# A change to a kernel

A Trainium2 kernel in raw Bass. Each change is traced through the code before it is run; then its result is given, and at the end why.

## The inputs

From the reference program:

~~~python
kernel_name = 'mk_adaln_ffn_d2_seqx_r8_21e392'
~~~

The reference program's inputs, by name, type and shape:

~~~text
x: float32 [128, 32, 512]
cond_128: float32 [128, 128]
fside_S_0: float32 [32]
L0_cond_weight: float32 [32, 8, 9]
L0_cond_c_weight: float32 [32, 128]
L0_ffn_W_base: float32 [512, 512]
L0_ffn_b_base: float32 [512]
L0_ffn_W_router: float32 [8, 512]
L0_ffn_A: float32 [8, 16, 512]
L0_ffn_B: float32 [8, 512, 16]
L1_cond_W0: float32 [128, 128]
L1_cond_b0: float32 [128]
L1_cond_W1: float32 [128, 128]
L1_cond_b1: float32 [128]
L1_cond_W2: float32 [128, 8]
L1_cond_b2: float32 [8]
L1_cond_weight: float32 [8, 32, 32, 1]
L1_cond_bias_k: float32 [8, 32]
L1_ffn_W_base: float32 [512, 512]
L1_ffn_b_base: float32 [512]
L1_ffn_W_router: float32 [8, 512]
L1_ffn_A: float32 [8, 16, 512]
L1_ffn_B: float32 [8, 512, 16]
~~~

## The kernel

This version passes the check below. Parts that the changes do not touch are left out, as marked.

~~~python
import numpy as np
import concourse.bass as bass
from concourse import mybir
from contextlib import ExitStack
F32 = mybir.dt.float32
F32R = mybir.dt.float32r
U32 = mybir.dt.uint32
ALU = mybir.AluOpType
ACT = mybir.ActivationFunctionType
AX = mybir.AxisListType
P = 128
N, C, D = 128, 32, 512
SPT = P // C
TILES = N // SPT
TAPS, GROUPS = 9, 4
PH = 16
NB = D // PH
CG = C // GROUPS
REACH = PH // 2
PAIRS = GROUPS // 2
XCOLS = GROUPS + PAIRS
QUART = 4
KT = D // P
assert NB * SPT == P and CG * PH == P and PH == QUART * KT
E, R = 8, 16
ER = E * R
AR = ER + E
SCALING = 2.0
LORA = SCALING / 2
ATT = 2 * N + 2 * E
FIRST_KS, LAST_KS = slice(0, 2), slice(2, 4)
HI, LO = 0, 1
DH = D // 2
OUT = slice(AR, AR + DH)
SPLITS = [(HI, HI), (HI, LO), (LO, HI)]
LAST = TILES - 1
LOOP_FROM = 3
UNROLL = 3
MOVES = QUART * SPT
ROUNDS = (TILES - 2 - LOOP_FROM) // UNROLL
assert LOOP_FROM + ROUNDS * UNROLL == TILES - 2
LINKS = [4, 5]
IOTA = slice(AR + DH, AR + DH + 2 * E)
EQUAL = slice(IOTA.stop, IOTA.stop + 2 * E)
WEIGHED = slice(EQUAL.stop, EQUAL.stop + 2 * E)
PACK = {"condT": N, "cw": C, "W0": P, "W1": P, "W2": E, "side": C, "b0": 1, "b1": 1,
        "b2": E, "ident": P, "iota": E, "own": SPT * E}
def build(nc, d):
    ctx = ExitStack()
    with ctx:
        def sb(name, shape, dt=F32):
            return ctx.enter_context(nc.sbuf_tensor(name, shape, dt))
        def bank(name):
            return ctx.enter_context(nc.psum_tensor(name, [P, 512], F32))
        def sem(name):
            return ctx.enter_context(nc.semaphore(name))
        conv_w = sb("conv_w", [P, XCOLS, P])
        wa_raw = [sb(f"wa_raw{y}", [P, KT, AR + DH]) for y in range(2)]
        wb_raw = [sb(f"wb_raw{y}", [P, KT, DH]) for y in range(2)]
        lb_raw = [sb(f"lb_raw{y}", [P, D]) for y in range(2)]
        wa = [sb(f"wa{y}", [P, 2, KT, AR + DH], F32R) for y in range(2)]
        wb = [sb(f"wb{y}", [P, 2, KT, DH], F32R) for y in range(2)]
        lb_w = [sb(f"lb_w{y}", [P, 2, D], F32R) for y in range(2)]
        bias = [sb(f"bias{y}", [P, D]) for y in range(2)]
        pack = sb("pack", [P, sum(PACK.values())])
        at = dict(zip(PACK, np.cumsum([0, *PACK.values()])))
        condT, cw_sb, w0_sb, w1_sb, w2_sb, side_sb, b0_sb, b1_sb, b2_sb, ident, iota, own = (
            pack[:, int(at[k]):int(at[k]) + n] for k, n in PACK.items())
        some_cond = sb("some_cond", [P, 2, P])
        some_bias = sb("some_bias", [P, 3, C])
        conv_bias = sb("conv_bias", [P, TILES, C])
        hid = sb("hid", [P, 2, N])
        att_m = sb("att_m", [P, SPT, E])
        att_mT = sb("att_mT", [SPT * E, N])
        kern_sb = sb("kern_sb", [SPT * E, C * C])
# ... lines 76 to 83 left out
        x_first = sb("x_first", [P, XCOLS, P])
# ... lines 85 to 88 left out
        y0 = sb("y0", [P, D])
# ... lines 90 to 106 left out
        hw = [sb(f"hw{y}", [P, ER]) for y in range(2)]
        hwT = [[sb(f"hwT{y}_{p}", [P, P], F32R) for p in range(2)] for y in range(2)]
        ps_conv, ps_t0 = bank("ps_conv"), bank("ps_t0")
        ps_mix = ctx.enter_context(nc.psum_tensor("ps_mix", [P, 2, 512], F32))
        ps_out = [ctx.enter_context(nc.psum_tensor(f"ps_out{y}", [P, 2, 512], F32)) for y in range(2)]
        att = ps_mix[:, 1, ATT:ATT + 4 * E].rearrange("p (a e) -> p a e", e=E)
        att_s = ps_mix[:, 1, ATT + 4 * E:ATT + 4 * E + 4]
        ps_hwT = [ps_out[0][:, 1, 0:P], ps_t0[:, 0:P]]
        l_wa, l_wb, l_lb, l_bias = ([sem(f"l_{n}{y}") for y in range(2)] for n in ("wa", "wb", "lb", "bias"))
        l_conv, l_pack, l_kern = sem("l_conv"), sem("l_pack"), sem("l_kern")
        bias_stored, l_bias_conv = sem("bias_stored"), sem("l_bias_conv")
        y_stored, y_loaded = sem("y_stored"), sem("y_loaded")
        x_loaded, tok_loaded, stored = sem("x_loaded"), sem("tok_loaded"), sem("stored")
        y0_half, moved = sem("y0_half"), sem("moved")
        wa_hi, wa_lo, wb_hi, wb_lo, lb_hi, lb_lo = (
            [sem(f"{n}{y}") for y in range(2)] for n in ("wa_hi", "wa_lo", "wb_hi", "wb_lo", "lb_hi", "lb_lo"))
        zeros_ready, ones_ready = sem("zeros_ready"), sem("ones_ready")
        cond_ready, cb_mm, cb_ready = sem("cond_ready"), sem("cb_mm"), sem("cb_ready")
        mlp_mm, mlp_act, mlp_dve = sem("mlp_mm"), sem("mlp_act"), sem("mlp_dve")
        mixk_mm, mixb_ready, mix_zero = sem("mixk_mm"), sem("mixb_ready"), sem("mix_zero")
        k_summed, sums_mm, sums_ready = sem("k_summed"), sem("sums_mm"), sem("sums_ready")
        mix_nat_ready, mix_stored, mix_loaded = sem("mix_nat_ready"), sem("mix_stored"), sem("mix_loaded")
        mix_first = sem("mix_first")
        names = ["xb", "conv", "y0", "x1", "x1b", "mix", "passed", "bb", "out"]
        s = {n: sem("s_" + n) for n in names}
# ... lines 132 to 134 left out
        last_half, bias_added = sem("last_half"), sem("bias_added")
        def need(eng, semaphore, value):
            if isinstance(value, int) and value <= 0:
                return
            eng.wait_ge(semaphore, value)
        def stages(eng, step):
            def at(t):
                step(t, lambda k: 0 <= t + k < TILES)
            for t in range(2, LOOP_FROM):
                at(t)
            with eng.Fori(0, ROUNDS) as i:
                t = i * UNROLL + LOOP_FROM
                for j in range(UNROLL):
                    step(t + j, lambda k: True)
            at(LAST - 1)
        def out_banks(y, t):
            return ps_out[0] if isinstance(t, int) and t == LAST else ps_out[y]
        def features(y, t, part):
            return yT[0][part] if isinstance(t, int) and t == LAST else yT[y][part]
        def by_sample(t):
            return y_raw[:, :].rearrange("p (n k c) -> p n k c", n=SPT, c=C)
        def by_part(part):
            return yT[0][part][:, :, :].rearrange("p k (n c) -> p n k c", c=C)
        def first_move(q, n):
            return (y_first[q * NB:(q + 1) * NB, :, n * C:(n + 1) * C],
                    y0_first[n * NB:(n + 1) * NB, q * P:(q + 1) * P].rearrange("p (k c) -> p k c", c=C))
        def mixed():
            return ps_mix[:, 0, :].rearrange("p (k t) -> p k t", t=P)
        def mixing(t):
            return mix[:, bass.ds(t * SPT, SPT), :].rearrange("p a b -> p (a b)")
        def mixing_half(q):
            return mix_nat[:, q * 512:(q + 1) * 512], (ps_mix[:, 0, :], ps_out[1][:, 1, :])[q]
        block = ctx.enter_context(nc.Block())
        @block.sync
        def _(sp):
            def load_x(t):
                need(sp, s["conv"], t)
                sp.dma_start(x_raw[:, :, :], d["x_phase"][t]).then_inc(x_loaded, 16)
            def store_y(t):
                sp.wait_ge(s["y0"], t + 1)
                sp.dma_start(d["y_scratch"][t].rearrange("q p x -> p q x"),
                             y0[:, :].rearrange("p (q x) -> p q x", q=QUART)).then_inc(y_stored, 16)
            def load_y(t):
                sp.wait_ge(y_stored, t * 16)
                sp.dma_start(y_raw[:, :], d["y_scratch"][t].rearrange("q (b n) x -> (q b) (n x)", n=SPT)
                             ).then_inc(y_loaded, 16)
            def load_weights(y):
                sp.dma_start(wa_raw[y][:, :, :], d[f"wa{y}"]).then_inc(l_wa[y], 16)
                sp.dma_start(wb_raw[y][:, :, :], d[f"wb{y}"]).then_inc(l_wb[y], 16)
            def load_tok(t):
                need(sp, s["xb"], t)
                sp.dma_start(x_tok[:, :], d["x_tok"][t]).then_inc(tok_loaded, 16)
            sp.dma_start(conv_w[:, :, :], d["conv_w"]).then_inc(l_conv, 16)
            sp.dma_start(x_first[:, :, :], d["x_phase"][0]).then_inc(x_loaded, 16)
            sp.dma_start(pack[:, :], d["pack"]).then_inc(l_pack, 16)
            sp.wait_ge(x_loaded, 16)
            sp.dma_start(x_raw[:, :, :], d["x_phase"][1]).then_inc(x_loaded, 16)
            load_weights(0)
            sp.dma_start(lb_raw[0][:, :], d["lb0"]).then_inc(l_lb[0], 16)
            sp.dma_start(kern_sb[:, :], d["kern"]).then_inc(l_kern, 16)
            sp.dma_start(bk_sb[:, :], d["bk"]).then_inc(l_kern, 16)
            load_tok(0)
            sp.dma_start(bias[0][:, :], d["bias0"]).then_inc(l_bias[0], 16)
            sp.wait_ge(cb_ready, 1)
            sp.dma_start(d["bias_scratch"], some_bias[:, 2, :]).then_inc(bias_stored, 16)
            store_y(1)
            load_weights(1)
            load_y(1)
            sp.wait_ge(bias_stored, 16)
            for n in range(SPT):
                sp.dma_start(conv_bias[n::SPT, :, :],
                             d["bias_scratch"][n::SPT, :].unsqueeze(0).to_broadcast([NB, TILES, C])
                             ).then_inc(l_bias_conv, 16)
            sp.dma_start(lb_raw[1][:, :], d["lb1"]).then_inc(l_lb[1], 16)
            sp.dma_start(bias[1][:, :], d["bias1"]).then_inc(l_bias[1], 16)
            load_x(2)
            load_tok(1)
            sp.wait_ge(mix_zero, 1)
            sp.wait_ge(mix_nat_ready, 2)
            for n in range(SPT):
                sp.dma_start(mix[n * C:(n + 1) * C, n, :],
                             mix_nat[n:n + 1, :].rearrange("p (i o) -> p i o", o=C)).then_inc(mix_first, 16)
            sp.dma_start(d["scratch"], mix_nat[:, :]).then_inc(mix_stored, 16)
            sp.wait_ge(mix_stored, 16)
            for j in range(SPT):
                sp.dma_start(mix[j * C:(j + 1) * C, SPT + j::SPT, :],
                             d["scratch"][SPT + j::SPT, :].rearrange("t (i o) -> i t o", o=C)).then_inc(mix_loaded, 16)
            def store(t, result=res):
                sp.wait_ge(s["out"], t + 1)
                sp.dma_start(d["out"][t], result[:, :]).then_inc(stored, 16)
            def step(t, has):
                if has(2):
                    load_x(t + 2)
                load_tok(t + 1)
                if has(-2):
                    store(t - 2)
                if has(2):
                    store_y(t + 2)
                    load_y(t + 2)
            store_y(2)
            load_y(2)
            load_x(3)
            load_tok(2)
            store_y(3)
            load_y(3)
            stages(sp, step)
            store(LAST - 2)
            store(LAST - 1)
            for half in range(2):
                sp.wait_ge(s["out"], LAST + 1 + half)
                sp.dma_start(d["out"][LAST][:, half * DH:(half + 1) * DH],
                             res_last[:, half * DH:(half + 1) * DH]).then_inc(stored, 16)
            sp.wait_ge(stored, 16 * (TILES + 1))
        @block.tensor
        def _(pe):
            mm = nc.tensor.matmul
            def conv(t):
                first = isinstance(t, int) and t == 0
                if first:
                    pe.wait_ge(l_conv, 16)
                x = x_first if first else x_raw
                need(pe, s["y0"], t)
                pe.wait_ge(x_loaded, 16 * (t + 1))
                for g in range(GROUPS):
                    mm(ps_conv[:, g * P:(g + 1) * P], x[:, g, :], conv_w[:, g, :], start=(g == 0), stop=False,
                       skip_group_check=True)
                for pair in range(PAIRS):
                    out = ps_conv[:, 2 * pair * P:2 * (pair + 1) * P].rearrange("p (g x) -> p g x", g=2)
                    last = mm(out[:, :, P // 2:], x[:, GROUPS + pair, :],
                              conv_w[:, GROUPS + pair, :].rearrange("p (g x) -> p g x", g=2),
                              start=False, stop=True, skip_group_check=True)
                last.then_inc(s["conv"], 1)
            def first_product_0():
                pe.wait_ge(l_wa[0], 16)
                pe.wait_ge(moved, MOVES)
                for k in range(KT):
                    last = mm(ps_out[0][:, 0, 0:AR + DH], y_first[:, k, :], wa_raw[0][:, k, :],
                              start=(k == 0), stop=(k == KT - 1), skip_group_check=True)
                last.then_inc(s["ar"][0], 1)
            def second_product_0():
                pe.wait_ge(l_wb[0], 16)
                for k in range(KT):
                    last = mm(ps_out[0][:, 1, OUT], y_first[:, k, :], wb_raw[0][:, k, :],
                              start=(k == 0), stop=False, skip_group_check=True)
                last.then_inc(s["base"][0], 1)
            def first_product(y, t, before_low=None):
                opens = isinstance(t, int) and t == 1 - y
                if opens:
                    pe.wait_ge(wa_hi[y], 2)
                    if y == 1:
                        pe.wait_ge(mix_nat_ready, 2)
                if not (y == 1 and isinstance(t, int) and t == LAST):
                    need(pe, s["x1"] if y == 0 else s["out"], t)
                pe.wait_ge(s["yh"][y], t + y)
                for n, (dp, wp) in enumerate(SPLITS):
                    if wp == LO and opens:
                        pe.wait_ge(wa_lo[y], 2)
                    if dp == LO:
                        if before_low:
                            before_low()
                        pe.wait_ge(s["yl"][y], t + y)
                    for k in range(KT):
                        last = mm(out_banks(y, t)[:, 0, 0:AR + DH], features(y, t, dp)[:, k, :], wa[y][:, wp, k, :],
                                  start=(n == 0 and k == 0), stop=(n == len(SPLITS) - 1 and k == KT - 1),
                                  skip_group_check=True)
                last.then_inc(s["ar"][y], 1)
            def second_product(y, t):
                if isinstance(t, int) and t == 1 - y:
                    pe.wait_ge(wb_hi[y], 1)
                    pe.wait_ge(wb_lo[y], 1)
                for n, (dp, wp) in enumerate(SPLITS):
                    for k in range(KT):
                        last = mm(out_banks(y, t)[:, 1, OUT], features(y, t, dp)[:, k, :], wb[y][:, wp, k, :],
                                  start=(n == 0 and k == 0), stop=False, skip_group_check=True)
                last.then_inc(s["base"][y], 1)
            def turn_hw(y, t):
                pe.wait_ge(s["hw"][y], t + 1)
                if y == 1 and isinstance(t, int) and t == 0:
                    pe.wait_ge(sums_ready, 2)
                mm(ps_hwT[y], hw[y][:, :], ident, is_transpose=True, start=(y == 1), stop=True,
                   skip_group_check=True).then_inc(s["hwt"][y], 1)
            def b_product(y, t):
                if isinstance(t, int) and t == 0:
                    pe.wait_ge(lb_hi[y], 1)
                    pe.wait_ge(lb_lo[y], 1)
                pe.wait_ge(s["hwh"][y], t + 1)
                for half in range(2):
                    for n, (dp, wp) in enumerate(SPLITS):
                        if half == 0 and dp == LO:
                            pe.wait_ge(s["hwl"][y], t + 1)
                        last = mm(out_banks(y, t)[:, half, OUT], hwT[y][dp][:, :],
                                  lb_w[y][:, wp, half * DH:(half + 1) * DH],
                                  start=False, stop=(n == len(SPLITS) - 1), skip_group_check=True)
                    if half == 0 and y == 1 and isinstance(t, int) and t == LAST:
                        last.then_inc(last_half, 1)
                last.then_inc(s["b"][y], 1)
            def mix_product(t):
                need(pe, s["yl"][1], t)
                pe.wait_ge(s["x1"], t + 1)
                if isinstance(t, int) and t < 2:
                    pe.wait_ge(mix_first if t == 0 else mix_loaded, 16 * SPT)
                for k in range(KT):
                    last = mm(ps_mix[:, 0, k * P:(k + 1) * P], x1[:, k * P:(k + 1) * P], mixing(t), start=True, stop=True)
                last.then_inc(s["mix"], 1)
            def keep_busy(count):
                pe.wait_ge(zeros_ready, 1)
                for _ in range(count):
                    mm(ps_out[0][:, 0, :], zeros[:, 0:P], zeros[:, :], start=True, stop=True)
            keep_busy(9)
            conv(0)
            pe.wait_ge(l_pack, 16)
            mm(ps_mix[:, 1, 0:N], w0_sb, condT, start=True, stop=True).then_inc(mlp_mm, 1)
            pe.wait_ge(cond_ready, 2)
            for n, cond in enumerate((some_cond[:, 0, :], some_cond[:, 1, :], condT)):
                last = mm(ps_mix[:, 0, n * C:(n + 1) * C], cond, cw_sb, start=True, stop=True)
            last.then_inc(cb_mm, 1)
            pe.wait_ge(mlp_act, 1)
            mm(ps_mix[:, 1, N:2 * N], w1_sb, hid[:, 0, :], start=True, stop=True).then_inc(mlp_mm, 1)
            def kernel_scores():
                pe.wait_ge(mlp_act, 2)
                mm(ps_mix[:, 1, 2 * N:2 * N + E], hid[:, 1, :], w2_sb, start=True, stop=True).then_inc(mlp_mm, 1)
            def turn_probabilities():
                pe.wait_ge(mlp_dve, 9)
                nc.tensor.transpose(ps_mix[0:SPT * E, 1, 0:N], att_m[:, :, :].rearrange("p a b -> p (a b)"),
                                    ident).then_inc(mlp_mm, 1)
            def mixing_setup():
                pe.wait_ge(mlp_dve, 10)
                pe.wait_ge(l_kern, 32)
                mm(ps_mix[:, 1, N:2 * N], bk_sb[:, :], att_mT[:, :], start=True, stop=True).then_inc(mlp_mm, 1)
                for q in range(2):
                    mm(mixing_half(q)[1], att_mT[:, :], kern_sb[:, q * 512:(q + 1) * 512],
                       start=True, stop=True).then_inc(mixk_mm, 1)
            def column_sums_product():
                pe.wait_ge(ones_ready, 1)
                pe.wait_ge(k_summed, 3)
                pe.wait_ge(mixb_ready, 1)
                mm(ps_t0[:, 0:AR + DH], ones[:, :], k_sum[:, 0:AR + DH], start=True, stop=True)
                mm(ps_mix[:, 1, 0:DH], ones[:, :], k_sum[:, AR + DH:AR + D], start=True, stop=True).then_inc(sums_mm, 1)
            def step(t, has):
                first_product(0, t)
                mix_product(t - 1)
                if has(-2):
                    turn_hw(1, t - 2)
                second_product(0, t)
                if has(-2):
                    b_product(1, t - 2)
                if has(2):
                    conv(t + 2)
                first_product(1, t - 1, before_low=lambda: turn_hw(0, t))
                b_product(0, t)
                second_product(1, t - 1)
            kernel_scores()
            conv(1)
            first_product_0()
            turn_probabilities()
            mixing_setup()
            second_product_0()
            turn_hw(0, 0)
            b_product(0, 0)
            conv(2)
            first_product(0, 1)
            mix_product(0)
            second_product(0, 1)
            conv(3)
# ... lines 399 to 419 left out
        def _(act):
            def copy(dst, src):
                return nc.scalar.activation(dst, src, ACT.Copy)
            def move_first(q, n):
                dst, src = first_move(q, n)
                copy(dst, src).then_inc(moved, 1)
            def high_wa_part(y, ks):
                act.wait_ge(l_wa[y], 16)
                copy(wa[y][:, HI, ks, :], wa_raw[y][:, ks, :]).then_inc(wa_hi[y], 1)
            def high_wb(y):
                act.wait_ge(l_wb[y], 16)
                copy(wb[y][:, HI, :, :], wb_raw[y][:, :, :]).then_inc(wb_hi[y], 1)
            def high_lb(y):
                act.wait_ge(l_lb[y], 16)
                nc.scalar.activation(lb_w[y][:, HI, :], lb_raw[y][:, :], ACT.Copy, scale=LORA).then_inc(lb_hi[y], 1)
            def probabilities():
                act.wait_ge(mlp_dve, 3)
                nc.scalar.activation(att[:, 2, :], att[:, 1, :], ACT.Tanh).then_inc(mlp_act, 1)
            def weigh(y, t):
                act.wait_ge(s["top"][y], t + 1)
                nc.scalar.activation(half_top[y][:, :], top[y][:, 0:2], ACT.Copy, scale=0.5).then_inc(s["half"][y], 1)
                act.wait_ge(s["half"][y], t + 1)
                for k in range(2):
                    nc.scalar.activation(wts[y][:, k:k + 1], top[y][:, 1 - k:2 - k], ACT.Tanh, scale=-0.5,
                                         bias=half_top[y][:, k:k + 1]).then_inc(s["wts"][y], 1)
            def high_y(t):
                act.wait_ge(y_loaded, t * 16)
                if not (isinstance(t, int) and t == 1):
                    act.wait_ge(s["base"][0], t)
                copy(by_part(HI), by_sample(t)).then_inc(s["yh"][0], 1)
            def save_sums():
                act.wait_ge(sums_mm, 1)
                copy(column_sums[:, 0:AR + DH], ps_t0[:, 0:AR + DH]).then_inc(sums_ready, 1)
                copy(column_sums[:, AR + DH:AR + D], ps_mix[:, 1, 0:DH]).then_inc(sums_ready, 1)
            def pass_bias(t):
                if isinstance(t, int) and t == 0:
# ... lines 456 to 460 left out
                    need(act, s["bb"], t)
                nc.scalar.activation(passed[:, :], column_sums[:, AR:AR + D], ACT.Copy,
                                     scale=mix_bias[:, bass.ds(t, 1)]).then_inc(s["passed"], 1)
            def turned_hw(y, t):
                act.wait_ge(s["hwt"][y], t + 1)
                need(act, s["b"][y], t)
                copy(hwT[y][HI][:, :], ps_hwT[y]).then_inc(s["hwh"][y], 1)
            def turned1(t):
                act.wait_ge(s["mix"], t + 1)
                if isinstance(t, int) and t == LAST:
                    act.wait_ge(s["base"][0], LAST + 1)
                else:
                    need(act, s["base"][1], t)
                copy(features(1, t, HI)[:, :, :], mixed()).then_inc(s["yh"][1], 1)
            def step(t, has):
                if has(-2):
                    turned_hw(1, t - 2)
                turned1(t - 1)
                weigh(0, t)
                high_y(t + 1)
                turned_hw(0, t)
                weigh(1, t - 1)
                pass_bias(t)
            nc.scalar.preload_act_table(ACT.Gelu)
            act.wait_ge(l_pack, 16)
            act.wait_ge(mlp_mm, 1)
            nc.scalar.activation(hid[:, 0, :], ps_mix[:, 1, 0:N], ACT.Gelu, bias=b0_sb).then_inc(mlp_act, 1)
            act.wait_ge(mlp_mm, 2)
            nc.scalar.activation(hid[:, 1, :], ps_mix[:, 1, N:2 * N], ACT.Gelu, bias=b1_sb).then_inc(mlp_act, 1)
            act.wait_ge(y0_half, 1)
            for n in range(SPT):
                move_first(0, n)
            act.wait_ge(s["y0"], 1)
            for n in range(SPT - 1):
                move_first(3, n)
            probabilities()
            high_wa_part(0, FIRST_KS)
            high_wa_part(0, LAST_KS)
            high_wb(0)
            weigh(0, 0)
            high_lb(0)
            for q in range(2):
                act.wait_ge(mixk_mm, q + 1)
                copy(*mixing_half(q)).then_inc(mix_nat_ready, 1)
            high_y(1)
            turned_hw(0, 0)
            high_wa_part(1, FIRST_KS)
            high_wa_part(1, LAST_KS)
            high_wb(1)
            turned1(0)
            weigh(0, 1)
            high_y(2)
# ... lines 513 to 530 left out
        def _(dve):
            v = nc.vector
            def low(dst, src, hi):
                return v.tensor_tensor(dst, src, hi, ALU.subtract)
            def low_wa_part(y, ks, n):
                dve.wait_ge(wa_hi[y], n)
                low(wa[y][:, LO, ks, :], wa_raw[y][:, ks, :], wa[y][:, HI, ks, :].bitcast(F32)).then_inc(wa_lo[y], 1)
            def low_wb(y):
                dve.wait_ge(wb_hi[y], 1)
                low(wb[y][:, LO, :, :], wb_raw[y][:, :, :], wb[y][:, HI, :, :].bitcast(F32)).then_inc(wb_lo[y], 1)
            def low_lb(y):
                dve.wait_ge(lb_hi[y], 1)
                v.scalar_tensor_tensor(out=lb_w[y][:, LO, :], in0=lb_raw[y][:, :], scalar=LORA,
                                       in1=lb_w[y][:, HI, :].bitcast(F32), op0=ALU.mult,
                                       op1=ALU.subtract).then_inc(lb_lo[y], 1)
            v.memset(zeros[:, :].bitcast(F32), 0.0).then_inc(zeros_ready, 1)
            dve.wait_ge(l_pack, 16)
            v.tensor_copy(some_cond[:, 0, :].rearrange("p (n b) -> p n b", b=NB),
                          condT[:, 0:SPT].unsqueeze(2).to_broadcast([P, SPT, NB])).then_inc(cond_ready, 1)
            v.tensor_copy(some_cond[:, 1, :].rearrange("p (b n) -> p b n", b=NB),
                          condT[:, SPT:2 * SPT].unsqueeze(1).to_broadcast([P, NB, SPT])).then_inc(cond_ready, 1)
            dve.wait_ge(cb_mm, 1)
            v.tensor_tensor(some_bias[:, :, :], ps_mix[:, 0, 0:3 * C].rearrange("p (a c) -> p a c", c=C),
                            side_sb.unsqueeze(1).to_broadcast([P, 3, C]), ALU.add).then_inc(cb_ready, 1)
            def scores():
                dve.wait_ge(mlp_mm, 3)
                v.tensor_tensor(att[:, 0, :], ps_mix[:, 1, 2 * N:2 * N + E], b2_sb, ALU.add).then_inc(mlp_dve, 1)
                dve.wait_ge(mlp_dve, 1)
                v.tensor_reduce(att_s[:, 0:1], att[:, 0, :], AX.X, ALU.max).then_inc(mlp_dve, 1)
                dve.wait_ge(mlp_dve, 2)
                v.tensor_scalar(att[:, 1, :], att[:, 0, :], att_s[:, 0:1], 0.5, ALU.subtract,
                                ALU.mult).then_inc(mlp_dve, 1)
            def probabilities():
                dve.wait_ge(mlp_act, 3)
                v.tensor_scalar(att[:, 1, :], att[:, 2, :], -1.0, 1.0, ALU.mult, ALU.add).then_inc(mlp_dve, 1)
                dve.wait_ge(mlp_dve, 4)
                v.reciprocal(att[:, 3, :], att[:, 1, :]).then_inc(mlp_dve, 1)
                dve.wait_ge(mlp_dve, 5)
                v.tensor_scalar(att[:, 0, :], att[:, 3, :], 2.0, -1.0, ALU.mult, ALU.add).then_inc(mlp_dve, 1)
                dve.wait_ge(mlp_dve, 6)
                v.tensor_reduce(att_s[:, 1:2], att[:, 0, :], AX.X, ALU.add).then_inc(mlp_dve, 1)
                dve.wait_ge(mlp_dve, 7)
                v.reciprocal(att_s[:, 2:3], att_s[:, 1:2]).then_inc(mlp_dve, 1)
                dve.wait_ge(mlp_dve, 8)
                v.scalar_tensor_tensor(out=att_m[:, :, :], in0=att[:, 0:1, :].to_broadcast([P, SPT, E]),
                                       scalar=att_s[:, 2:3], in1=own.rearrange("p (j e) -> p j e", e=E), op0=ALU.mult,
                                       op1=ALU.mult).then_inc(mlp_dve, 1)
            def turned_probabilities():
                dve.wait_ge(mlp_mm, 4)
                v.tensor_copy(att_mT[:, :], ps_mix[0:SPT * E, 1, 0:N]).then_inc(mlp_dve, 1)
            def mixing_biases():
                dve.wait_ge(mlp_mm, 5)
                v.tensor_reduce(mix_bias[:, :], ps_mix[:, 1, N:2 * N].rearrange("p (t j) -> p t j", j=SPT),
                                AX.X, ALU.add).then_inc(mixb_ready, 1)
            def pairs(y, t, columns):
                return out_banks(y, t)[:, 0, columns].rearrange("p (k e) -> p k e", e=E)
            def done(y, t, n):
                dve.wait_ge(s["route"][y], t * LINKS[y] + n)
            def held():
                v.memset(mark[:, :], 0.0)
            def add_mixing_bias(t, out, columns):
                return v.scalar_tensor_tensor(out=out[:, 0, columns], in0=column_sums[:, columns],
                                              scalar=mix_bias[:, bass.ds(t, 1)], in1=out[:, 0, columns],
                                              op0=ALU.mult, op1=ALU.add)
            def choose(y, t):
                def link(instruction):
                    instruction.then_inc(s["route"][y], 1)
                out = out_banks(y, t)
                logits = out[:, 0, ER:AR]
                if isinstance(t, int) and t == 0:
                    dve.wait_ge(s["ar"][y], 1)
                    if y == 1:
                        dve.wait_ge(sums_ready, 1)
                    v.tensor_copy(pairs(y, t, IOTA), iota.unsqueeze(1).to_broadcast([P, 2, E])).then_inc(iota_ready[y], 1)
                dve.wait_ge(s["ar"][y], t + 1)
                if y == 1:
                    columns = slice(ER, AR) if isinstance(t, int) and t == LAST else slice(0, AR)
                    link(add_mixing_bias(t, out, columns))
                    done(y, t, 1)
                held()
                v.max(top[y][:, :], logits).then_inc(s["top"][y], 1)
                dve.wait_ge(s["top"][y], t + 1)
                held()
                link(v.max_index(top_i[y][:, :], top[y][:, :], logits))
                done(y, t, y + 1)
                link(v.tensor_tensor(pairs(y, t, EQUAL), pairs(y, t, IOTA),
                                     top_i[y][:, 0:2].unsqueeze(2).to_broadcast([P, 2, E]), ALU.is_equal))
            def gate(y, t):
                def link(instruction):
                    instruction.then_inc(s["route"][y], 1)
                done(y, t, y + 2)
                dve.wait_ge(s["wts"][y], (t + 1) * 2)
                link(v.scalar_tensor_tensor(out=pairs(y, t, WEIGHED), in0=wts[y][:, :].unsqueeze(2).to_broadcast([P, 2, E]),
                                            scalar=1.0, in1=pairs(y, t, EQUAL), op0=ALU.add, op1=ALU.mult))
                done(y, t, y + 3)
                link(v.tensor_reduce(gates[y][:, :], pairs(y, t, WEIGHED).rearrange("p k e -> p e k"), AX.X, ALU.add))
                done(y, t, y + 4)
                v.tensor_tensor(hw[y][:, :].rearrange("p (e r) -> p e r", e=E),
                                out_banks(y, t)[:, 0, 0:ER].rearrange("p (e r) -> p e r", e=E),
                                gates[y][:, :].unsqueeze(2).to_broadcast([P, E, R]),
                                ALU.mult).then_inc(s["hw"][y], 1)
            def turned_hw(y, t):
                dve.wait_ge(s["hwh"][y], t + 1)
                low(hwT[y][LO][:, :], ps_hwT[y], hwT[y][HI][:, :].bitcast(F32)).then_inc(s["hwl"][y], 1)
            def halves(features):
                return features[:, :].rearrange("p (h d) -> p h d", h=2)
            def result(t, residual=x1b):
                dve.wait_ge(s["b"][1], t + 1)
                dve.wait_ge(s["x1b"], t + 1)
                need(dve, stored, t * 16)
                v.tensor_tensor(halves(res), ps_out[1][:, :, OUT], halves(residual), ALU.add).then_inc(s["out"], 1)
            def last_result():
                dve.wait_ge(s["x1b"], LAST + 1)
                for half in range(2):
# ... lines 645 to 648 left out
                    v.tensor_tensor(halves(res_last)[:, half, :], out_banks(1, LAST)[:, half, OUT],
                                    halves(base_bias)[:, half, :], ALU.add).then_inc(s["out"], 1)
            def middle(t):
                dve.wait_ge(s["b"][0], t + 1)
                dve.wait_ge(s["xb"], t + 1)
                need(dve, s["mix"], t)
                if isinstance(t, int) and t == 1:
                    dve.wait_ge(s["bb"], 1)
                else:
                    need(dve, s["x1b"], t)
                v.tensor_tensor(halves(x1), ps_out[0][:, :, OUT], halves(xb), ALU.add).then_inc(s["x1"], 1)
# ... lines 660 to 666 left out
            def first_conv_out():
                dve.wait_ge(s["conv"], 1)
                dve.wait_ge(cb_ready, 1)
                with_bias(y0_first, slice(0, 2), some_bias[:, 0, :]).then_inc(y0_half, 1)
                with_bias(y0_first, slice(2, 4), some_bias[:, 0, :]).then_inc(s["y0"], 1)
            def move_first(q, n):
                dst, src = first_move(q, n)
                v.tensor_copy(dst, src).then_inc(moved, 1)
            def conv_out(t):
                dve.wait_ge(s["conv"], t + 1)
                need(dve, y_stored, (t - 1) * 16)
                need(dve, s["yl"][0], t - 1)
                if isinstance(t, int) and t == 1:
                    the_bias = some_bias[:, 1, :]
                else:
                    if isinstance(t, int) and t == 2:
                        dve.wait_ge(l_bias_conv, 16 * SPT)
                    the_bias = conv_bias[:, bass.ds(t, 1), :].rearrange("p a c -> p (a c)")
                with_bias(y0, slice(0, QUART), the_bias).then_inc(s["y0"], 1)
            def turned1(t):
                dve.wait_ge(s["yh"][1], t + 1)
                low(features(1, t, LO)[:, :, :], mixed(), features(1, t, HI)[:, :, :].bitcast(F32)).then_inc(s["yl"][1], 1)
            def step(t, has):
                choose(0, t)
                if has(-2):
                    turned_hw(1, t - 2)
                turned1(t - 1)
                if has(-2):
                    result(t - 2)
                gate(0, t)
                if has(2):
                    conv_out(t + 2)
                turned_hw(0, t)
                choose(1, t - 1)
                middle(t)
                gate(1, t - 1)
            first_conv_out()
            dve.wait_ge(y0_half, 1)
            for n in range(SPT):
                move_first(1, n)
            dve.wait_ge(s["y0"], 1)
            for n in range(SPT):
                move_first(2, n)
            move_first(3, SPT - 1)
            scores()
            conv_out(1)
            probabilities()
            low_wa_part(0, FIRST_KS, 1)
            turned_probabilities()
            low_wa_part(0, LAST_KS, 2)
            choose(0, 0)
            low_wb(0)
            gate(0, 0)
            mixing_biases()
            low_lb(0)
            turned_hw(0, 0)
            low_wa_part(1, FIRST_KS, 1)
            middle(0)
            conv_out(2)
            low_wa_part(1, LAST_KS, 2)
            choose(0, 1)
            turned1(0)
            gate(0, 1)
            low_wb(1)
            conv_out(3)
            turned_hw(0, 1)
            low_lb(1)
            choose(1, 0)
            middle(1)
            gate(1, 0)
# ... lines 737 to 756 left out
        def _(pool):
            g = nc.gpsimd
            def low_y(t):
                pool.wait_ge(s["yh"][0], t)
                g.tensor_tensor(by_part(LO), by_sample(t), by_part(HI).bitcast(F32),
                                ALU.subtract).then_inc(s["yl"][0], 1)
            def form_xb(t):
                pool.wait_ge(tok_loaded, 16 * (t + 1))
                need(pool, s["x1"], t)
                g.tensor_tensor(xb[:, :], x_tok[:, :], bias[0][:, :], ALU.add).then_inc(s["xb"], 1)
            def form_base_bias(t):
                pool.wait_ge(s["passed"], t + 1)
                need(pool, s["x1b"], t)
                g.tensor_tensor(base_bias[:, :], passed[:, :], bias[1][:, :], ALU.add).then_inc(s["bb"], 1)
            def form_x1b(t, dst=x1b):
                if dst is x1b:
                    need(pool, s["out"], t)
                pool.wait_ge(s["x1"], t + 1)
                pool.wait_ge(s["bb"], t + 1)
                g.tensor_tensor(dst[:, :], x1[:, :], base_bias[:, :], ALU.add).then_inc(s["x1b"], 1)
            def step(t, has):
                form_base_bias(t - 1)
                form_xb(t)
                low_y(t + 1)
                form_x1b(t - 1)
            g.memset(mix[:, :, :], 0.0).then_inc(mix_zero, 1)
            g.memset(ones[:, :], 1.0).then_inc(ones_ready, 1)
            pool.wait_ge(l_bias[0], 16)
            form_xb(0)
            low_y(1)
            pool.wait_ge(l_wa[1], 16)
            g.tensor_tensor(k_sums[:, :, 0:AR + DH], wa_raw[1][:, 0:2, :], wa_raw[1][:, 2:4, :],
                            ALU.add).then_inc(k_summed, 1)
            pool.wait_ge(l_wb[1], 16)
            g.tensor_tensor(k_sums[:, :, AR + DH:AR + D], wb_raw[1][:, 0:2, :], wb_raw[1][:, 2:4, :],
                            ALU.add).then_inc(k_summed, 1)
            pool.wait_ge(k_summed, 2)
            g.tensor_tensor(k_sum[:, :], k_sums[:, 0, :], k_sums[:, 1, :], ALU.add).then_inc(k_summed, 1)
            pool.wait_ge(l_bias[1], 16)
            pool.wait_ge(s["x1"], 1)
            g.tensor_tensor(base_bias[:, :], x1[:, :], bias[1][:, :], ALU.add).then_inc(s["bb"], 1)
            form_xb(1)
            low_y(2)
            pool.wait_ge(s["passed"], 1)
            pool.wait_ge(s["bb"], 1)
            g.tensor_tensor(x1b[:, :], base_bias[:, :], passed[:, :], ALU.add).then_inc(s["x1b"], 1)
            stages(pool, step)
            form_base_bias(LAST - 1)
# ... lines 805 to 808 left out
def kernel(**inputs):
# ... lines 810 to 837 left out
    kern = np.tile(wk.transpose(0, 2, 1).reshape(E, C * C), (SPT, 1))
# ... lines 839 to 841 left out
    def weights(layer, order):
        wb, a, r, b = (i[f"L{layer}_ffn_{n}"] for n in ("W_base", "A", "W_router", "B"))
        return {
            f"wa{layer}": order(np.concatenate([a.reshape(ER, D).T, r.T, wb.T[:, :DH]], axis=1)),
            f"wb{layer}": order(wb.T[:, DH:]),
            f"lb{layer}": b.transpose(0, 2, 1).reshape(ER, D),
            f"bias{layer}": np.tile(i[f"L{layer}_ffn_b_base"], (P, 1)),
        }
    f = np.float32
    pack = {
# ... lines 852 to 854 left out
        "side": np.tile(i["fside_S_0"], (P, 1)),
        "b0": i["L1_cond_b0"][:, None], "b1": i["L1_cond_b1"][:, None],
        "b2": np.tile(i["L1_cond_b2"], (P, 1)),
        "ident": np.eye(P, dtype=f),
        "iota": np.tile(np.arange(E, dtype=f), (P, 1)),
        "own": np.repeat(np.tile(np.eye(SPT, dtype=f), (P // SPT, 1)), E, axis=1),
# ... lines 861 to 873 left out
    d = {k: nc.dram_tensor(f"in_{k}", a.shape, F32, kind="ExternalInput").ap() for k, a in arrays.items()}
    d["out"] = nc.dram_tensor("out", (TILES, P, D), F32, kind="ExternalOutput").ap()
    d["scratch"] = nc.dram_tensor("scratch", (N, C * C), F32, kind="Internal").ap()
    d["y_scratch"] = nc.dram_tensor("y_scratch", (TILES, QUART, P, P), F32, kind="Internal").ap()
    d["bias_scratch"] = nc.dram_tensor("bias_scratch", (N, C), F32, kind="Internal").ap()
# ... lines 879 to 882 left out
~~~

## The check

Each version is built for the chip and then run in the instruction-level simulator with its race detector on. The run must end, and the outputs must be finite and agree with the reference within bounds. A version can fail by a data race, a semaphore race, a deadlock, NaN or inf, wrong values, a read of memory that it has not written, or a refusal by the build. The simulator fills memory that was never written with NaN and refuses most reads of bytes that still belong to an earlier tile. The race detector takes semaphore waits and drains, with what follows from them, as order. Queue order serves between TensorE's matmuls and transposes, except in the row-tile case below; on another engine it does not order a compute instruction's write after an earlier compute instruction's read, whatever the distance. It also counts as data races, when nothing orders them, two engines on one PSUM bank and 32-partition quadrant, reads included; two matmuls from different row tiles of one tiling mode into one bank and quadrant; and two Pool instructions in which different Q7 cores both read or both write the same 16 partitions, the cores being counted from each operand's start partition. A wait on an engine's compute instruction covers its earlier compute instructions. Most reads of SBUF or PSUM bytes last written under another tensor's name are refused, padding included.

## Change 1, to the kernel above

~~~diff
--- before.py
+++ after.py
@@ -37,6 +37,7 @@
 LOOP_FROM = 3
 UNROLL = 3
 MOVES = QUART * SPT
+POOL_MOVES = [(2, 2), (2, 3), (3, 2), (3, 3)]
 ROUNDS = (TILES - 2 - LOOP_FROM) // UNROLL
 assert LOOP_FROM + ROUNDS * UNROLL == TILES - 2
 LINKS = [4, 5]
@@ -66,7 +67,7 @@
         at = dict(zip(PACK, np.cumsum([0, *PACK.values()])))
         condT, cw_sb, w0_sb, w1_sb, w2_sb, side_sb, b0_sb, b1_sb, b2_sb, ident, iota, own = (
             pack[:, int(at[k]):int(at[k]) + n] for k, n in PACK.items())
-        some_cond = sb("some_cond", [P, 2, P])
+        some_cond = sb("some_cond", [P, 3, P])
         some_bias = sb("some_bias", [P, 3, C])
         conv_bias = sb("conv_bias", [P, TILES, C])
         hid = sb("hid", [P, 2, N])
@@ -122,6 +123,7 @@
             [sem(f"{n}{y}") for y in range(2)] for n in ("wa_hi", "wa_lo", "wb_hi", "wb_lo", "lb_hi", "lb_lo"))
         zeros_ready, ones_ready = sem("zeros_ready"), sem("ones_ready")
         cond_ready, cb_mm, cb_ready = sem("cond_ready"), sem("cb_mm"), sem("cb_ready")
+        x_first_loaded, pool_moved = sem("x_first_loaded"), sem("pool_moved")
         mlp_mm, mlp_act, mlp_dve = sem("mlp_mm"), sem("mlp_act"), sem("mlp_dve")
         mixk_mm, mixb_ready, mix_zero = sem("mixk_mm"), sem("mixb_ready"), sem("mix_zero")
         k_summed, sums_mm, sums_ready = sem("k_summed"), sem("sums_mm"), sem("sums_ready")
@@ -147,6 +149,8 @@
                 for j in range(UNROLL):
                     step(t + j, lambda k: True)
             at(LAST - 1)
+        def turned(y, t):
+            return ps_hwT[1] if isinstance(t, int) and t == 0 else ps_hwT[y]
         def out_banks(y, t):
             return ps_out[0] if isinstance(t, int) and t == LAST else ps_out[y]
         def features(y, t, part):
@@ -185,9 +189,8 @@
                 need(sp, s["xb"], t)
                 sp.dma_start(x_tok[:, :], d["x_tok"][t]).then_inc(tok_loaded, 16)
             sp.dma_start(conv_w[:, :, :], d["conv_w"]).then_inc(l_conv, 16)
-            sp.dma_start(x_first[:, :, :], d["x_phase"][0]).then_inc(x_loaded, 16)
+            sp.dma_start(x_first[:, :, :], d["x_phase"][0]).then_inc(x_first_loaded, 16)
             sp.dma_start(pack[:, :], d["pack"]).then_inc(l_pack, 16)
-            sp.wait_ge(x_loaded, 16)
             sp.dma_start(x_raw[:, :, :], d["x_phase"][1]).then_inc(x_loaded, 16)
             load_weights(0)
             sp.dma_start(lb_raw[0][:, :], d["lb0"]).then_inc(l_lb[0], 16)
@@ -195,26 +198,30 @@
             sp.dma_start(bk_sb[:, :], d["bk"]).then_inc(l_kern, 16)
             load_tok(0)
             sp.dma_start(bias[0][:, :], d["bias0"]).then_inc(l_bias[0], 16)
-            sp.wait_ge(cb_ready, 1)
+            load_x(2)
+            store_y(1)
+            sp.dma_start(wa_raw[1][:, :, :], d["wa1"]).then_inc(l_wa[1], 16)
+            load_y(1)
+            sp.dma_start(wb_raw[1][:, :, :], d["wb1"]).then_inc(l_wb[1], 16)
+            sp.wait_ge(cb_ready, 2)
             sp.dma_start(d["bias_scratch"], some_bias[:, 2, :]).then_inc(bias_stored, 16)
-            store_y(1)
-            load_weights(1)
-            load_y(1)
-            sp.wait_ge(bias_stored, 16)
-            for n in range(SPT):
-                sp.dma_start(conv_bias[n::SPT, :, :],
-                             d["bias_scratch"][n::SPT, :].unsqueeze(0).to_broadcast([NB, TILES, C])
-                             ).then_inc(l_bias_conv, 16)
-            sp.dma_start(lb_raw[1][:, :], d["lb1"]).then_inc(l_lb[1], 16)
-            sp.dma_start(bias[1][:, :], d["bias1"]).then_inc(l_bias[1], 16)
-            load_x(2)
             load_tok(1)
             sp.wait_ge(mix_zero, 1)
             sp.wait_ge(mix_nat_ready, 2)
             for n in range(SPT):
                 sp.dma_start(mix[n * C:(n + 1) * C, n, :],
                              mix_nat[n:n + 1, :].rearrange("p (i o) -> p i o", o=C)).then_inc(mix_first, 16)
+            sp.wait_ge(bias_stored, 16)
+            for n in range(SPT):
+                sp.dma_start(conv_bias[n::SPT, :, :],
+                             d["bias_scratch"][n * TILES:(n + 1) * TILES, :].unsqueeze(0).to_broadcast([NB, TILES, C])
+                             ).then_inc(l_bias_conv, 16)
+            load_x(3)
+            store_y(2)
             sp.dma_start(d["scratch"], mix_nat[:, :]).then_inc(mix_stored, 16)
+            load_y(2)
+            sp.dma_start(lb_raw[1][:, :], d["lb1"]).then_inc(l_lb[1], 16)
+            sp.dma_start(bias[1][:, :], d["bias1"]).then_inc(l_bias[1], 16)
             sp.wait_ge(mix_stored, 16)
             for j in range(SPT):
                 sp.dma_start(mix[j * C:(j + 1) * C, SPT + j::SPT, :],
@@ -231,11 +238,8 @@
                 if has(2):
                     store_y(t + 2)
                     load_y(t + 2)
-            store_y(2)
-            load_y(2)
-            load_x(3)
+            store_y(3)
             load_tok(2)
-            store_y(3)
             load_y(3)
             stages(sp, step)
             store(LAST - 2)
@@ -254,7 +258,10 @@
                     pe.wait_ge(l_conv, 16)
                 x = x_first if first else x_raw
                 need(pe, s["y0"], t)
-                pe.wait_ge(x_loaded, 16 * (t + 1))
+                if first:
+                    pe.wait_ge(x_first_loaded, 16)
+                else:
+                    pe.wait_ge(x_loaded, 16 * t)
                 for g in range(GROUPS):
                     mm(ps_conv[:, g * P:(g + 1) * P], x[:, g, :], conv_w[:, g, :], start=(g == 0), stop=False,
                        skip_group_check=True)
@@ -264,10 +271,13 @@
                               conv_w[:, GROUPS + pair, :].rearrange("p (g x) -> p g x", g=2),
                               start=False, stop=True, skip_group_check=True)
                 last.then_inc(s["conv"], 1)
-            def first_product_0():
+            def first_product_0(before_last):
                 pe.wait_ge(l_wa[0], 16)
-                pe.wait_ge(moved, MOVES)
+                pe.wait_ge(moved, MOVES - len(POOL_MOVES))
+                pe.wait_ge(pool_moved, len(POOL_MOVES))
                 for k in range(KT):
+                    if k == KT - 1:
+                        before_last()
                     last = mm(ps_out[0][:, 0, 0:AR + DH], y_first[:, k, :], wa_raw[0][:, k, :],
                               start=(k == 0), stop=(k == KT - 1), skip_group_check=True)
                 last.then_inc(s["ar"][0], 1)
@@ -311,7 +321,8 @@
                 pe.wait_ge(s["hw"][y], t + 1)
                 if y == 1 and isinstance(t, int) and t == 0:
                     pe.wait_ge(sums_ready, 2)
-                mm(ps_hwT[y], hw[y][:, :], ident, is_transpose=True, start=(y == 1), stop=True,
+                mm(turned(y, t), hw[y][:, :], ident, is_transpose=True,
+                   start=(y == 1 or isinstance(t, int) and t == 0), stop=True,
                    skip_group_check=True).then_inc(s["hwt"][y], 1)
             def b_product(y, t):
                 if isinstance(t, int) and t == 0:
@@ -340,14 +351,15 @@
                 pe.wait_ge(zeros_ready, 1)
                 for _ in range(count):
                     mm(ps_out[0][:, 0, :], zeros[:, 0:P], zeros[:, :], start=True, stop=True)
-            keep_busy(9)
+            def biases_product(n, cond):
+                return mm(ps_t0[:, (n + 4) * C:(n + 5) * C], cond, cw_sb, start=True, stop=True)
+            keep_busy(7)
             conv(0)
             pe.wait_ge(l_pack, 16)
             mm(ps_mix[:, 1, 0:N], w0_sb, condT, start=True, stop=True).then_inc(mlp_mm, 1)
-            pe.wait_ge(cond_ready, 2)
-            for n, cond in enumerate((some_cond[:, 0, :], some_cond[:, 1, :], condT)):
-                last = mm(ps_mix[:, 0, n * C:(n + 1) * C], cond, cw_sb, start=True, stop=True)
-            last.then_inc(cb_mm, 1)
+            pe.wait_ge(cond_ready, 3)
+            for n in range(2):
+                biases_product(n, some_cond[:, n, :]).then_inc(cb_mm, 1)
             pe.wait_ge(mlp_act, 1)
             mm(ps_mix[:, 1, N:2 * N], w1_sb, hid[:, 0, :], start=True, stop=True).then_inc(mlp_mm, 1)
             def kernel_scores():
@@ -361,6 +373,7 @@
                 pe.wait_ge(mlp_dve, 10)
                 pe.wait_ge(l_kern, 32)
                 mm(ps_mix[:, 1, N:2 * N], bk_sb[:, :], att_mT[:, :], start=True, stop=True).then_inc(mlp_mm, 1)
+                biases_product(2, some_cond[:, 2, :]).then_inc(cb_mm, 1)
                 for q in range(2):
                     mm(mixing_half(q)[1], att_mT[:, :], kern_sb[:, q * 512:(q + 1) * 512],
                        start=True, stop=True).then_inc(mixk_mm, 1)
@@ -383,13 +396,13 @@
                 first_product(1, t - 1, before_low=lambda: turn_hw(0, t))
                 b_product(0, t)
                 second_product(1, t - 1)
+            conv(1)
             kernel_scores()
-            conv(1)
-            first_product_0()
-            turn_probabilities()
+            keep_busy(2)
+            first_product_0(before_last=turn_probabilities)
             mixing_setup()
+            turn_hw(0, 0)
             second_product_0()
-            turn_hw(0, 0)
             b_product(0, 0)
             conv(2)
             first_product(0, 1)
@@ -464,7 +477,7 @@
             def turned_hw(y, t):
                 act.wait_ge(s["hwt"][y], t + 1)
                 need(act, s["b"][y], t)
-                copy(hwT[y][HI][:, :], ps_hwT[y]).then_inc(s["hwh"][y], 1)
+                copy(hwT[y][HI][:, :], turned(y, t)).then_inc(s["hwh"][y], 1)
             def turned1(t):
                 act.wait_ge(s["mix"], t + 1)
                 if isinstance(t, int) and t == LAST:
@@ -491,19 +504,18 @@
             for n in range(SPT):
                 move_first(0, n)
             act.wait_ge(s["y0"], 1)
-            for n in range(SPT - 1):
-                move_first(3, n)
+            move_first(3, 0)
+            high_wa_part(0, FIRST_KS)
             probabilities()
-            high_wa_part(0, FIRST_KS)
             high_wa_part(0, LAST_KS)
             high_wb(0)
+            high_lb(0)
             weigh(0, 0)
-            high_lb(0)
             for q in range(2):
                 act.wait_ge(mixk_mm, q + 1)
                 copy(*mixing_half(q)).then_inc(mix_nat_ready, 1)
+            turned_hw(0, 0)
             high_y(1)
-            turned_hw(0, 0)
             high_wa_part(1, FIRST_KS)
             high_wa_part(1, LAST_KS)
             high_wb(1)
@@ -549,9 +561,14 @@
                           condT[:, 0:SPT].unsqueeze(2).to_broadcast([P, SPT, NB])).then_inc(cond_ready, 1)
             v.tensor_copy(some_cond[:, 1, :].rearrange("p (b n) -> p b n", b=NB),
                           condT[:, SPT:2 * SPT].unsqueeze(1).to_broadcast([P, NB, SPT])).then_inc(cond_ready, 1)
-            dve.wait_ge(cb_mm, 1)
-            v.tensor_tensor(some_bias[:, :, :], ps_mix[:, 0, 0:3 * C].rearrange("p (a c) -> p a c", c=C),
-                            side_sb.unsqueeze(1).to_broadcast([P, 3, C]), ALU.add).then_inc(cb_ready, 1)
+            v.tensor_copy(some_cond[:, 2, :].rearrange("p (n t) -> p n t", t=TILES),
+                          condT.rearrange("p (t n) -> p n t", n=SPT)).then_inc(cond_ready, 1)
+            def biases(first, count, n):
+                dve.wait_ge(cb_mm, first + count)
+                v.tensor_tensor(some_bias[:, first:first + count, :],
+                                ps_t0[:, (first + 4) * C:(first + count + 4) * C].rearrange("p (a c) -> p a c", c=C),
+                                side_sb.unsqueeze(1).to_broadcast([P, count, C]), ALU.add).then_inc(cb_ready, 1)
+            biases(0, 2, 1)
             def scores():
                 dve.wait_ge(mlp_mm, 3)
                 v.tensor_tensor(att[:, 0, :], ps_mix[:, 1, 2 * N:2 * N + E], b2_sb, ALU.add).then_inc(mlp_dve, 1)
@@ -631,7 +648,7 @@
                                 ALU.mult).then_inc(s["hw"][y], 1)
             def turned_hw(y, t):
                 dve.wait_ge(s["hwh"][y], t + 1)
-                low(hwT[y][LO][:, :], ps_hwT[y], hwT[y][HI][:, :].bitcast(F32)).then_inc(s["hwl"][y], 1)
+                low(hwT[y][LO][:, :], turned(y, t), hwT[y][HI][:, :].bitcast(F32)).then_inc(s["hwl"][y], 1)
             def halves(features):
                 return features[:, :].rearrange("p (h d) -> p h d", h=2)
             def result(t, residual=x1b):
@@ -705,28 +722,29 @@
             for n in range(SPT):
                 move_first(1, n)
             dve.wait_ge(s["y0"], 1)
-            for n in range(SPT):
-                move_first(2, n)
-            move_first(3, SPT - 1)
+            move_first(2, 0)
+            move_first(2, 1)
+            move_first(3, 1)
             scores()
             conv_out(1)
             probabilities()
+            turned_probabilities()
+            choose(0, 0)
             low_wa_part(0, FIRST_KS, 1)
-            turned_probabilities()
+            gate(0, 0)
             low_wa_part(0, LAST_KS, 2)
-            choose(0, 0)
-            low_wb(0)
-            gate(0, 0)
             mixing_biases()
+            biases(2, 1, 2)
             low_lb(0)
             turned_hw(0, 0)
-            low_wa_part(1, FIRST_KS, 1)
+            low_wb(0)
             middle(0)
             conv_out(2)
-            low_wa_part(1, LAST_KS, 2)
+            low_wa_part(1, FIRST_KS, 1)
             choose(0, 1)
             turned1(0)
             gate(0, 1)
+            low_wa_part(1, LAST_KS, 2)
             low_wb(1)
             conv_out(3)
             turned_hw(0, 1)
@@ -781,12 +799,19 @@
                 form_x1b(t - 1)
             g.memset(mix[:, :, :], 0.0).then_inc(mix_zero, 1)
             g.memset(ones[:, :], 1.0).then_inc(ones_ready, 1)
+            pool.wait_ge(ones_ready, 1)
+            pool.wait_ge(s["y0"], 1)
+            for n, (q, sample) in enumerate(POOL_MOVES):
+                need(pool, pool_moved, n)
+                dst, src = first_move(q, sample)
+                g.tensor_copy(dst, src).then_inc(pool_moved, 1)
+            pool.wait_ge(pool_moved, len(POOL_MOVES))
             pool.wait_ge(l_bias[0], 16)
             form_xb(0)
-            low_y(1)
             pool.wait_ge(l_wa[1], 16)
             g.tensor_tensor(k_sums[:, :, 0:AR + DH], wa_raw[1][:, 0:2, :], wa_raw[1][:, 2:4, :],
                             ALU.add).then_inc(k_summed, 1)
+            low_y(1)
             pool.wait_ge(l_wb[1], 16)
             g.tensor_tensor(k_sums[:, :, AR + DH:AR + D], wb_raw[1][:, 0:2, :], wb_raw[1][:, 2:4, :],
                             ALU.add).then_inc(k_summed, 1)
~~~

### Trace

1. Hunks in order.
- `POOL_MOVES`: four (q, sample) pairs. `some_cond` grows to `[P, 3, P]` (512 more bytes per partition). New semaphores: `x_first_loaded`, `pool_moved`.
- `turned(y, t)`: for t == 0 both layers use `ps_hwT[1]`, which is `ps_t0[:, 0:P]`.
- SP: `x_first` gets its own semaphore. `load_x(2)`, `store_y(1)`, the layer 1 weights, `bias_scratch`, `conv_bias`, `load_x(3)` and the y loads are reordered, and `bias_scratch` becomes sample-major.
- PE: conv waits are renumbered, `first_product_0` takes `turn_probabilities` before its last matmul, and `turn_hw(0, 0)` moves into `ps_t0`. The bias products move from `ps_mix` bank 0 to `ps_t0[:, 128:224]`, the third of them inside `mixing_setup`.
- ACT and DVE: prologue reorder, and `biases` split into (0, 2) and (2, 1). Pool: four moves, with `low_y(1)` later.

2. Are the `x_loaded` counts right? Tile 1 raises it to 16 and `conv(1)` waits 16*1. `load_x(2)` waits `s["conv"]` >= 2, so tile 1 has landed and been read. It raises the count to 32, and `conv(2)` waits 32. `load_x(3)` waits conv >= 3, giving 48. In the loop, `load_x(t + 2)` waits `s["conv"]` >= t + 2 and each conv waits 16*t. Every increment follows the wait on the one before. `conv(0)` waits `x_first_loaded` 16. The final `stored` counts are untouched.

3. Does the sample-major `bias_scratch` hold the right rows? `some_cond[:, 2, n*32 + t]` = `condT[:, t*4 + n]`, since SPT = 4 and TILES = 32. Row n*32 + t therefore belongs to sample t*4 + n, and the read `[n * TILES:(n + 1) * TILES, :]` yields t = 0..31 of sample n. The old `[n::SPT]` gave the same values. The side term is one row tiled over the partitions, so the permutation does not disturb it.

4. Do the Pool moves cover everything in order? MOVES is 16. ACT moves (0, 0..3) and (3, 0), which is 5. DVE moves (1, 0..3), (2, 0), (2, 1) and (3, 1), which is 7. That makes 12 = MOVES - 4, and Pool supplies (2, 2), (2, 3), (3, 2), (3, 3). `pool.wait_ge(s["y0"], 1)` orders both halves of `y0_first`. `need(pool, pool_moved, n)` separates consecutive moves, and `ones_ready` is waited before the first, so Q7 core overlap is closed. The operands are in SBUF, which is legal for Pool. The product waits both semaphores.

5. Does the prologue deadlock? PE runs `conv(1)` (needs y0 1), then `kernel_scores` (needs mlp_act 2), then three matmuls, then `turn_probabilities` (needs mlp_dve 9). DVE reaches 9 through `scores`, `conv_out(1)` (needs conv 2, already issued) and `probabilities`, with ACT's Tanh after only `high_wa_part(0, FIRST_KS)`. `turned_probabilities` then makes 10 and lets `mixing_setup` run. `choose(0, 0)` needs `ar`, and ACT's `weigh(0, 0)` needs `top`. DVE's `gate` needs `wts`, and ACT gets there after its layer 0 weight copies, which wait on loads alone. SP reaches `conv_bias` after `mix_nat_ready` 2, which needs only PE's `mixk_mm`. DVE's `conv_out(2)` needs that load, and SP's `load_x(3)` needs `conv(2)`, which follows `b_product(0, 0)`. No cycle appears.

6. Is `y_raw` reused safely? `load_y(2)` follows `store_y(2)`, which waits y0 3. That is `conv_out(2)`, which waits `s["yl"][0]` >= 1 from `low_y(1)`. ACT's `high_y(1)` precedes `low_y(1)` through `s["yh"][0]`. Moving `low_y(1)` behind the first `k_sums` add delays it without removing a wait.

7. `ps_t0` is a `[P, 512]` F32 tensor: 2 KiB per partition, one whole bank. First users: PE writes columns 128:192 with cb_mm 1 and 2, and DVE `biases(0, 2, 1)` waits cb_mm 2 and reads them. PE's next write, `biases_product(2, ...)`, comes after `pe.wait_ge(mlp_dve, 10)`. That increment is a later DVE instruction than the read, so this pair is ordered.

8. Next users: `biases_product(2, ...)` gives cb_mm 3. DVE `biases(2, 1, 2)` waits 3 and reads `ps_t0[:, 192:224]`. PE goes on through the two `mixk_mm` matmuls to `turn_hw(0, 0)`, which writes `ps_t0[:, 0:P]`. Its only wait is `pe.wait_ge(s["hw"][y], t + 1)`, here hw[0] >= 1. Does that cover the DVE read? The increment is the last instruction of `gate(0, 0)`, and the DVE order is `gate(0, 0)`, `low_wa_part(0, LAST_KS, 2)`, `mixing_biases()`, `biases(2, 1, 2)`. The read comes after the increment, so the wait does not cover it. The `sums_ready` wait applies only to y == 1.

9. Could order run the other way, the read after the transpose? The read's wait is cb_mm 3, which precedes the transpose on PE. `mixing_biases` waits mlp_mm 5, earlier still. DVE first waits `hwh` in `turned_hw(0, 0)`, after the read. Neither side is ordered, although both use all four quadrants of one bank. The columns differ (0:128 against 192:224), but the Trainium skill's PSUM page says a different address in the same bank and quadrant still collides, and asks for guarding by bank and quadrant.

10. ACT adds a second pair: `turned_hw(0, 0)` reads `ps_t0[:, 0:P]` after `hwt` alone, which PE can raise while DVE is still before or in `biases(2, 1, 2)`. Reads against reads on one bank and quadrant count too.

11. Remaining places. `second_product_0` now shares no bank with the turned hw. The transpose's start=True clears bits in `ps_t0`, where nothing accumulates. `column_sums_product` is called in lines left out, so its position is not judged. SP's store of `some_bias[:, 2, :]` waits cb_ready 2, which is correct.

12. Weighing: values, counts and progress hold in the printed lines. Moving the third bias sum behind `gate(0, 0)` while `turn_hw(0, 0)` enters the same bank leaves a PE write and a DVE read unordered. The forecast is a data race on the `ps_t0` bank, met in the prologue before any output exists.

Verdict before the run: it fails with a data race (chance of passing: 6 in 100).

### Result

The version failed with a data race.

~~~text
PsumBankConflict: PSUM bank conflict (core 0): PE WRITE(ps_t0) and the earlier DVE READ(ps_t0) both use PSUM bank 1, partitions 0-31, and nothing orders them: the earlier instruction is DVE instruction #38 and engine PE is only synchronized with DVE instructions through #35.
Prior Instruction I-1351 : DVE TensorTensor wait:S[cb_mm]>=3 out=[dt.float32@some_bias_set+64:[[96, 128], [1, 32]]] in=[dt.float32@ps_t0_set+192:[[512, 128], [1, 32]], dt.float32@pack_set+424:[[634, 128], [1, 32]]] op=AluOpType.add  update:S[cb_ready]++1
Current Instruction I-284 :  PE Matmult wait:S[s_hw0]>=1 out=[dt.float32@ps_t0_set:[[512, 128], [1, 128]]] in=[dt.float32@pack_set+466:[[634, 128], [1, 128]], dt.float32@hw0_set:[[128, 128], [1, 128]]] start_tensor_calc=True stop_tensor_calc=True is_transpose=True tile_size=(128, 128) tile_position=(0, 0)  update:S[s_hwt0]++1
~~~

## Trying a fix

Steps 8 and 9 found this fault: `I-1351`, DVE #38 reading `ps_t0_set+192` behind `cb_mm` 3, against PE's `I-284`, whose `s_hw0` wait covers DVE only through #35. A PE wait for `cb_ready` 2 supplies the order, and through `hwt` also covers step 10's ACT read.

~~~diff
--- before.py
+++ after.py
@@ -320,4 +320,6 @@
             def turn_hw(y, t):
                 pe.wait_ge(s["hw"][y], t + 1)
+                if y == 0 and isinstance(t, int) and t == 0:
+                    pe.wait_ge(cb_ready, 2)
                 if y == 1 and isinstance(t, int) and t == 0:
                     pe.wait_ge(sums_ready, 2)
~~~

`cb_ready` reaches 2 only when the third bias sum has finished reading `ps_t0`, so the transpose and ACT's read behind it follow. No cycle arises: that DVE read needs `mlp_mm` 5 and `cb_mm` 3, both issued on PE before `turn_hw(0, 0)`. No memory or count changes. The remaining risk is a second conflict that the first one hid, likeliest around left-out lines such as the call of `column_sums_product` or the buffers behind `y_first` and `y0_first`. Chance of passing: 82 in 100.

The patched version passed the check.

The run confirms that the added wait removes the reported conflict and that no second fault shows in the simulator; the patched version was not run on a chip. The patch cures the fault. It gives up the overlap of the transpose, and of `second_product_0` queued behind it, with DVE's last weight part and bias sums. Moving `biases(2, 1, 2)` ahead of `gate(0, 0)` is another place.

## Why change 1 failed

The rule that decides the case is the check's own: two engines on one PSUM bank and 32-partition quadrant need an order, whichever columns they touch. Before the change, `turn_hw(0, 0)` wrote `ps_out[0]` and the biases were read from `ps_mix`, so the two shared no bank.

On a chip the results would be harmed if the two overlapped in time: the Trainium skill's PSUM page reports an error and mostly wrong reads for colliding engines.

The trace in hindsight. Step 8 decided it, and step 9 supplied the bank rule.

Step 5 has two slips. "then three matmuls" omits `keep_busy(2)`: five stand before `turn_probabilities`. "which needs only PE's `mixk_mm`" is false: ACT's copies also queue behind `weigh(0, 0)`, which waits `s["top"]` from `choose(0, 0)`. Neither creates a cycle in the printed order.

The second pair of step 10, ACT against DVE, is not named in the message. The patched version lacks it too.

The passing run supports steps 2 to 4 and 6, and step 5's finding of no deadlock, in the simulator.

To carry over. When a change moves a transpose or matmul into a PSUM bank that another engine still reads, check that a PE wait covers the last read of the whole bank and quadrant, counting only reads issued before the increment.
